# A change to a kernel

A Trainium2 kernel in raw Bass. Each change is traced through the code before it is run; then its result is given, and at the end why.

## The inputs

From the reference program:

~~~python
kernel_name = 'mk_vit_tower_d1_tok_img1024_r4_061dac'
~~~

The reference program's inputs, by name, type and shape:

~~~text
x: float32 [32, 3, 96, 96]
L0_tok_W: float32 [256, 768]
L0_tok_b: float32 [256]
L0_tok_cls_token: float32 [1, 1, 256]
L0_tok_pos_enc: float32 [1, 37, 256]
L0_attn_Wq: float32 [256, 256]
L0_attn_Wk: float32 [256, 256]
L0_attn_Wo: float32 [256, 256]
L0_attn_U_b: float32 [256, 64]
L0_attn_V_b: float32 [256, 64]
L0_attn_W_b: float32 [256, 64]
L0_attn_bias_b: float32 [256]
L0_attn_U_t: float32 [256, 64]
L0_attn_V_t: float32 [256, 64]
L0_attn_W_t: float32 [256, 64]
L0_attn_X_t: float32 [256, 64]
L0_attn_bias_t: float32 [256]
L0_attn_alpha: float32 []
L0_ffn_w_router: float32 [256, 8]
L0_ffn_b_router: float32 [8]
L0_ffn_w1: float32 [8, 256, 1024]
L0_ffn_b1: float32 [8, 1024]
L0_ffn_w2: float32 [8, 1024, 256]
L0_ffn_b2: float32 [8, 256]
~~~

## The kernel

This version passes the check below. Parts that the changes do not touch are left out, as marked.

~~~python
import concourse.bass as bass
from concourse import mybir
from contextlib import ExitStack
import numpy as np
B, CH, IMG, PATCH = 32, 3, 96, 16
NP_ = IMG // PATCH
T = NP_ * NP_ + 1
N = B * T
D = 256
KD = D // 128
R = 64
NE, F = 8, 1024
KF = F // 128
CAP = max(1, int(1.25 * N / NE))
SLOT_TILES = 2
PAIRS = KF // 2
SL = CAP + CAP % 2
ST = 96
SIZES = [min(ST, SL - s * ST) for s in range(SLOT_TILES)]
TT = 128
NT = -(-N // TT)
LAST = N - (NT - 1) * TT
KP = CH * PATCH * PATCH // 128
GROUPS = [(0, 3), (3, 3), (6, 2), (8, 2)]
HELD = 1
BRIDGES = {('slots', 0): 2}
WARM_UP = 6
CHOICES = [(0, 6), (6, 4)]
ENDS = [0] + [-(-(t0 + n) * TT // T) for t0, n in GROUPS[:2]] + [B]
PATCHES = list(zip(ENDS[:-1], ENDS[1:]))
NP2 = T - 1
FIRST = PATCHES[0][1] * NP2
PIECES = [(0, 1), (1, 3), (3, KP)]
SPLIT = (1, 2)
PARTED = (0, 1)
INSIDE = KP // 2 - 1
GROUP = max(n for _, n in GROUPS) * TT
EVEN = max(GROUPS[g][1] for g in PARTED) * TT
WIDE = max(PATCHES[g][1] - PATCHES[g][0] for g in SPLIT) * NP2
EPS = 1e-5
VECS = T + 4
READ = NE + 1
FLOOR = -87.5
SC = NE * SLOT_TILES
PARTS = 3
ID_SUM = 2
ID_PARTS = ID_SUM + 1
EVEN_ROWS = 16
NOWHERE = 1000.0
def layout(*widths):
    ends = np.cumsum(widths)
    return [slice(int(e - w), int(e)) for w, e in zip(widths, ends)]
C_ID, C_SCALE, C_NEG, C_IOTA, C_IDS, C_TRASH, C_EPS = layout(128, T, TT, SL + 1, ID_SUM * NT, SC, 1)
A_WQ, A_WK, A_WO, A_V, A_W, A_U, A_X = layout(KD * D, KD * D, KD * D, *(4 * [KD * 2 * R]))
# ... lines 55 to 68 left out
def even_runs(rows):
    whole = rows // EVEN_ROWS * EVEN_ROWS
    return [(0, whole), (whole, rows)] if whole < rows else [(0, rows)]
def blocks(a):
    return a.reshape(-1, 128, a.shape[-1]).transpose(1, 0, 2).reshape(128, -1)
def vit_block(nc, first, patches, const, vectors, attn, w1, w2, b2_rows, xrows, out):
    f32r = mybir.dt.float32r
    f32, bf16, i32, u32 = mybir.dt.float32, mybir.dt.bfloat16, mybir.dt.int32, mybir.dt.uint32
    ALU, ACT, AX = mybir.AluOpType, mybir.ActivationFunctionType, mybir.AxisListType
    with ExitStack() as ctx:
        def sb(name, shape, dt=f32):
            return ctx.enter_context(nc.sbuf_tensor(name, shape, dt))
        def sem(name):
            return ctx.enter_context(nc.semaphore(name))
# ... lines 83 to 88 left out
        eps_col = cst[:, C_EPS]
        def wide(ap, k=KD):
            return ap.rearrange("p (k n) -> p k n", k=k)
        def grid(row, tiles, k, n, p=TT):
            return row.rearrange("p (a b n) -> p a b n", a=1, b=1).broadcast_to((p, tiles, k, n))
        def spread(per_choice, tiles, n, p=TT):
            return per_choice.rearrange("p t (k a) -> p t k a", a=1).broadcast_to((p, tiles, 2, n))
# ... lines 96 to 101 left out
        att = sb("att", [128, A_X.stop])
# ... lines 103 to 106 left out
        patch_t = sb("patch_t", [128, KP * (B * NP2 - FIRST)])
        split = [sb(f"split{i}", [128, max(KF * D, KP * width)], f32r) for i, width in enumerate((D, D, WIDE, WIDE))]
        tok_h, tok_l = (wide(t[:, 0:KP * D], KP) for t in split[:2])
        patch_h, patch_l = (wide(t[:, 0:KP * WIDE], KP) for t in split[2:])
        w2_h, w2_l = ([wide(split[i][:, 0:KF * D], KF) for i in pair] for pair in ((0, 2), (1, 3)))
        h_t = sb("h_t", [128, KD, N])
        h2_t = sb("h2_t", [128, KD, N])
        xn_t = [sb(f"xn_t{q}", [128, KD, GROUP]) for q in range(2)]
# ... lines 115 to 119 left out
        h2 = sb("h2", [TT, NT, D])
        onehot = sb("onehot", [TT, NT, SL])
        rows_in = [sb(f"rows_in{q}", [ST, SLOT_TILES, D]) for q in range(2)]
        def held(i, k):
            return first_t[:, :, :].rearrange("p k d -> p (k d)")[:, i * SL:(i + k) * SL].rearrange("p (k s) -> p k s", k=k)
        hid, buf_t = held(0, KF), [held(KF, KD), held(KF + KD, KD)]
        hid_hl = sb("hid_hl", [128, KF, 2, SL], f32r)
        flat_parts = hid_hl[:, :, :, :].rearrange("p f a s -> p (f a s)")
        xn_parts = {0: [wide(flat_parts[:, i * KD * EVEN:(i + 1) * KD * EVEN]) for i in range(2)],
                    1: [wide(t[:, :, :].rearrange("p k n -> p (k n)")[:, 0:KD * EVEN]) for t in (patch_h, patch_l)]}
        out_t, out_low = held(KF + 2 * KD, KD), held(KF + 3 * KD, KD)
        out_s = [sb(f"out_s{q}", [ST, SLOT_TILES, D]) for q in range(2)]
        w1_s = [wide(w, KD) for w in (sb("w1_even", [128, KD * F])[:, :], patch_t[:, 0:KD * F])]
        w2_s = [wide(w, KF) for w in (sb("w2_even", [128, KF * D])[:, :], patch_t[:, KD * F:KD * F + KF * D])]
        m_a = sb("m_a", [128, KD, 2 * R])
        m_c = sb("m_c", [128, KD, 2 * R])
        m_h, m_l = (sb(n, [128, 3, KD, 2 * R], f32r) for n in ("m_h", "m_l"))
        uw = sb("uw", [128, D])
        u_scale = sb("u_scale", [128, 1])
        bias_s = sb("bias_s", [128, KD])
        bias_o = sb("bias_o", [128, KD])
        table = sb("table", [128, KD, T])
        wr_c = sb("wr_c", [128, KD, READ])
        read_s = sb("read_s", [TT, NT, READ])
        squares = sb("squares", [TT, NT])
        mean_mat = sb("mean_mat", [128, 128])
# ... lines 146 to 186 left out
        ps = ctx.enter_context(nc.psum_tensor("ps", [128, 8 * 512], f32))
        def bank(b):
            return ps[:, b * 512:(b + 1) * 512]
        MARKS_BANK = 6
        DOWN_BANKS = (4, 7)
# ... lines 192 to 199 left out
        patch_used = sem("patch_used")
        psum_filled = sem("psum_filled")
        dve_drained = sem("dve_drained")
        act_drained = sem("act_drained")
        dve_step = sem("dve_step")
        var_ready, std_ready = sem("var_ready"), sem("std_ready")
        means_read, squared = sem("means_read"), sem("squared")
        stats1_ready, stats2_ready = sem("stats1_ready"), sem("stats2_ready")
        rows_stored = [sem(f"rows_stored{g}") for g in range(len(GROUPS))]
        out_stored = sem("out_stored")
        added = sem("added")
        out_free = sem("out_free")
        below_ready, exp_ready = sem("below_ready"), sem("exp_ready")
        coef_ready = sem("coef_ready")
        chosen_ready = sem("chosen_ready")
        w1_in = [sem(f"w1_in{q}") for q in range(2)]
        w2_in = [sem(f"w2_in{q}") for q in range(2)]
        onehot_ready, picked = sem("onehot_ready"), sem("picked")
        places_known, rows_marked = sem("places_known"), sem("rows_marked")
        marks_ready, marks_looked, src_ready, dst_ready = (
            sem(n) for n in ("marks_ready", "marks_looked", "src_ready", "dst_ready"))
        gathered = [sem(f"gathered{q}") for q in range(2)]
        in_turned, buf_ready, half_ready = sem("in_turned"), sem("buf_ready"), sem("half_ready")
        up_done, hid_ready, down_done, out_t_ready = (
            sem(n) for n in ("up_done", "hid_ready", "down_done", "out_t_ready"))
        out_turned, out_s_ready = sem("out_turned"), sem("out_s_ready")
        logits_read, biases_ready = sem("logits_read"), sem("biases_ready")
        slots_known = sem("slots_known")
        w2_high, w2_split = sem("w2_high"), sem("w2_split")
        hid_high, hid_split, low_read = sem("hid_high"), sem("hid_split"), sem("low_read")
        prepared = sem("prepared")
        last_b2_in = sem("last_b2_in")
        A, B_, C, E = range(len(GROUPS))
        UNITS = [("proj", A, 0), ("mac", 0, 2), ("uw", 0, 1), ("norm1", A, 0), ("proj", B_, 3), ("norm1", B_, 3),
                 ("xn_t", A, 1), ("proj", C, 2), ("a", A, 0), ("norm1", C, 1), ("xn_t", B_, 3), ("zc", A, 2),
                 ("zc", B_, 3), ("xn_t", C, 1), ("a", B_, 2), ("norm1", E, 1), ("zc", C, 3), ("y", A, 0), ("y", B_, 2),
                 ("xn_t", E, 1), ("norm2", A, 0), ("zc", E, 1), ("a", E, 3), ("norm2", B_, 2), ("a", C, 1), ("y", E, 3),
                 ("y", C, 1), ("norm2", E, 3), ("norm2", C, 1), ("slots", 0, 0), ("pick", 0, 2), ("slots", 1, 0),
                 ("pick", 1, 2)]
        PLACE = {(kind, n): u for u, (kind, n) in enumerate(unit[:2] for unit in UNITS if unit[0] != "pick")}
        PICK_SLOT = 2
        DVE_ORDER = [("proj", A), ("uw", 0), ("proj", B_), ("stats1", B_), ("xn_low", A), ("rstd1", B_), ("proj", C),
# ... lines 242 to 245 left out
        ACT_ORDER = [("mac", 0), ("root1", A), ("norm1", A), ("xn_high", A), ("m_high", 0), ("root1", B_), ("norm1", B_),
# ... lines 247 to 250 left out
        POOL_ORDER = (A, B_, C)
        EARLY = [("stats1", A), ("rstd1", A)]
        LAST_READ = {"proj": "proj", "uw": "uw", "zc": "sums", "a": "prod", "y": "add_up", "slots": "count",
                     "mac": "mac", "norm1": "norm1"}
        def last_read(kind, n):
            if kind == "xn_t":
                return ("xn_low", n) if n in PARTED else ("xn_copy", n)
            if kind == "norm2":
                return max(("rows2", n), ("keep2", n), key=ACT_ORDER.index)
            return LAST_READ[kind], n
        READS = [last_read(kind, n) for kind, n, _ in UNITS if kind != "pick"]
        READS += [step for step in ACT_ORDER if step[0] in ("rows2", "keep2") and step not in READS]
        DVE_READS = [step for step in DVE_ORDER if step in READS]
        ACT_READS = [step for step in ACT_ORDER if step in READS]
        def drained(eng, kind, n):
            done(eng, last_read(kind, n))
        def done(eng, step):
            if step in DVE_READS:
                eng.wait_ge(dve_drained, DVE_READS.index(step) + 1)
            else:
                eng.wait_ge(act_drained, ACT_READS.index(step) + 1)
        def nth(order, kinds, step):
            return [s for s in (EARLY if order is DVE_ORDER else []) + order if s[0] in kinds].index(step) + 1
        def slot(kind, n):
            s = next(unit[2] for unit in UNITS if unit[:2] == (kind, n))
            return ps[:, s * 1024:(s + 1) * 1024]
        def slots_at(n):
            return slot("slots", n)[0:TT, 0:CHOICES[n][1] * NE]
        pick_slot = wide(ps[:, PICK_SLOT * 1024:(PICK_SLOT + 1) * 1024])[:, :, 0:SL]
        def filled(eng, kind, n):
            eng.wait_ge(psum_filled, PLACE[kind, n] + 1)
            return slots_at(n) if kind == "slots" else slot(kind, n)
        def rows_of(t):
            return TT if t < NT - 1 else LAST
        def patch_cols(g):
            a, b = PATCHES[g]
            return KP * (a * NP2 - FIRST), KP * (b * NP2 - FIRST)
        def tile_parts(a, b):
            return [(TT, a, b)] if b < NT else [(TT, a, NT - 1), (LAST, NT - 1, NT)]
        def group_cols(g):
            t0, n = GROUPS[g]
            return t0 * TT, min(N, (t0 + n) * TT)
        def group_width(g):
            c0, c1 = group_cols(g)
            return c1 - c0
        def patch_width(g):
            return (PATCHES[g][1] - PATCHES[g][0]) * NP2
        def raw_patches(g):
            return wide(patch_t[:, slice(*patch_cols(g))], KP)
        block = ctx.enter_context(nc.Block())
        @block.sync
        def _(sp):
            for i, (a, b) in enumerate(PIECES):
                w = D + FIRST
                sp.dma_start(first_t[:, a:b].rearrange("p k d -> p (k d)"), first[:, a * w:b * w]).then_inc(first_in[i], 16)
            sp.dma_start(vecs[:, :], vectors).then_inc(vec_in, 16)
            sp.dma_start(att[:, :], attn).then_inc(attn_in, 16)
            for g in range(1, len(PATCHES)):
                c0, c1 = patch_cols(g)
                sp.dma_start(patch_t[:, c0:c1], patches[:, c0:c1]).then_inc(patch_in[g], 16)
                if g == 1:
                    sp.dma_start(cst[:, :], const).then_inc(const_in, 16)
            def load_w1(e, q):
                sp.dma_start(w1_s[q], w1[e].rearrange("(k p) f -> p k f", p=128)).then_inc(w1_in[q], 16)
            def load_w2(e, q):
                sp.dma_start(w2_s[q], w2[e].rearrange("(k p) d -> p k d", p=128)).then_inc(w2_in[q], 16)
            for e in range(2):
                if e == 1:
                    sp.wait_ge(psum_filled, PLACE["proj", len(PATCHES) - 1] + 1)
                load_w1(e, e)
                load_w2(e, e)
            sp.wait_ge(pool_set, 2)
            for s, size in enumerate(SIZES):
                sp.dma_start(out[N + s * ST:N + s * ST + size], zeros[0:size, :]).then_inc(out_stored, 16)
            def store_rows(dram, rows, t0, n, stored):
                whole = n - (t0 + n == NT)
                for a, b in even_runs(TT):
                    sp.dma_start(dram[t0 * TT:(t0 + whole) * TT].rearrange("(t p) d -> p t d", p=TT)[a:b],
                                 rows[a:b, t0:t0 + whole]).then_inc(stored, 16)
                if whole < n:
                    for a, b in even_runs(LAST):
                        sp.dma_start(dram[N - LAST + a:N - LAST + b], rows[a:b, NT - 1]).then_inc(stored, 16)
            for step in ACT_ORDER:
                if step[0] == "rows2":
                    done(sp, step)
                    store_rows(xrows, xn, *GROUPS[step[1]], rows_stored[step[1]])
                elif step[0] == "keep2":
                    done(sp, step)
                    store_rows(out, h2, *GROUPS[step[1]], out_stored)
            sp.wait_ge(gathered[1], 16 * SLOT_TILES)
            for n in range(len(GROUPS)):
                drained(sp, "a", n)
            sp.dma_start(last_b2, b2_rows).then_inc(last_b2_in, 16)
            with sp.Fori(0, NE // 2 - 1) as i:
                for q in range(2):
                    e = 2 * i + q + 2
                    sp.wait_ge(up_done, (e - 1) * PAIRS)
                    load_w1(e, q)
                    sp.wait_ge(down_done, (e - 1) * KD)
                    load_w2(e, q)
            sp.wait_ge(added, NE * 16 * SLOT_TILES)
        @block.gpsimd
        def _(pool):
            pool.memset(mean_mat[:, :], 1.0 / D).then_inc(pool_set, 1)
            pool.memset(zeros[:, :], 0.0).then_inc(pool_set, 1)
            pool.memset(u_scale[:, :], 1.0).then_inc(pool_set, 1)
            pool.memset(ones[:, :], 1.0).then_inc(pool_set, 1)
            pool.memset(logit[:, NT - 1:NT], 0.0).then_inc(pool_set, 1)
            def by_image(ap):
                return ap.rearrange("p (b t) -> p b t", t=T)
            images = by_image(same_image[:, :])
            pool.memset(images[:, :, 0:1], 0.0).then_inc(pool_set, 1)
# ... lines 363 to 383 left out
            def gather(e, q):
                if e > SLOT_TILES:
                    pool.wait_ge(in_turned, e - 2)
                for s in range(SLOT_TILES):
                    c = e * SLOT_TILES + s
                    pool.indirect_dma_start(
                        out=rows_in[q][0:SIZES[s], s, :], out_offset=None, in_=xrows[:, :],
                        in_offset=bass.IndirectOffsetOnAxis(ap=src_row[0:SIZES[s], c:c + 1], axis=0),
                    ).then_inc(gathered[q], 16)
            def add_out(e, q):
                if e == 0:
                    pool.wait_ge(out_stored, 16 * (len(SIZES) + len(GROUPS) * len(even_runs(TT)) + len(even_runs(LAST))))
                else:
                    pool.wait_ge(added, e * 16 * SLOT_TILES)
                pool.sem_inc(out_free, 1)
                for s in range(SLOT_TILES):
# ... lines 400 to 406 left out
            for g, (t0, n) in enumerate(GROUPS):
                pool.wait_ge(rows_stored[g], 16 * (len(even_runs(TT)) + (t0 + n == NT) * len(even_runs(LAST))))
            pool.memset(spare[:, :], 0.0)
            pool.wait_ge(src_ready, 1)
# ... lines 411 to 419 left out
        def _(act):
            def copy(dst, src):
                return act.activation(dst, src, ACT.Copy)
            def take_roots(kind, g):
                base, parts = (0 if kind == "root1" else NT), tile_parts(GROUPS[g][0], sum(GROUPS[g]))
                if kind == "root1":
                    act.wait_ge(var_ready, nth(DVE_ORDER, ("stats1",), ("stats1", g)))
                    for r, a, b in parts:
                        ins = act.activation(std[0:r, a:b], mv[0:r, a:b, 1], ACT.Sqrt, bias=eps_col[0:r])
                else:
                    act.wait_ge(squared, nth(ACT_ORDER, ("squares2",), ("squares2", g)))
                    for r, a, b in parts:
                        ins = act.activation(std[0:r, base + a:base + b], squares[0:r, a:b], ACT.Sqrt,
                                             bias=eps_col[0:r], scale=1.0 / D)
                ins.then_inc(std_ready, 1)
            def means2(g):
                t0, n = GROUPS[g]
                p = filled(act, "norm2", g)
                for r, a, b in tile_parts(t0, t0 + n):
                    raw = p[0:r, 3 * D + (a - t0) * READ:3 * D + (b - t0) * READ]
                    ins = copy(read_s[0:r, a:b], raw.rearrange("p (t e) -> p t e", e=READ))
                ins.then_inc(means_read, 1)
            def sum_squares(g):
                act.wait_ge(means_read, nth(ACT_ORDER, ("means2",), ("means2", g)))
                drained(act, "xn_t", g)
                p = slot("norm2", g)
                t0, n = GROUPS[g]
                for i in range(n):
                    t = t0 + i
                    r = rows_of(t)
                    ins = act.activation(xn[0:r, t], p[0:r, i * D:(i + 1) * D], ACT.Square, bias=read_s[0:r, t, NE:],
                                         scale=-1.0, accum_out=squares[0:r, t:t + 1])
                ins.then_inc(squared, 1)
            def normalise(p, g, base):
                t0, n = GROUPS[g]
                for i in range(n):
                    t = t0 + i
                    r = rows_of(t)
                    ins = act.activation(xn[0:r, t], p[0:r, i * D:(i + 1) * D], ACT.Identity,
                                         bias=nmr[0:r, base + t:base + t + 1], scale=rstd[0:r, base + t:base + t + 1])
                return ins
            def rows2(g):
                act.wait_ge(stats2_ready, nth(DVE_ORDER, ("rstd2",), ("rstd2", g)))
                normalise(slot("norm2", g), g, NT).then_inc(act_drained, 1)
            def keep2(g):
                p = slot("norm2", g)
                t0, n = GROUPS[g]
                whole = n - (t0 + n == NT)
                ins = copy(h2[:, t0:t0 + whole], p[0:TT, 0:whole * D].rearrange("p (t d) -> p t d", t=whole))
                if whole < n:
                    ins = copy(h2[0:LAST, NT - 1], p[0:LAST, whole * D:n * D])
                ins.then_inc(act_drained, 1)
# ... lines 472 to 476 left out
            def patches_high(g, inside=None):
                act.wait_ge(patch_in[g], 16)
                for k in range(KP):
                    if g != SPLIT[0] and k < KP - 1:
                        act.wait_ge(patch_used, (SPLIT.index(g) - 1) * (KP - 1) + k + 1)
                    elif g != SPLIT[0]:
                        act.wait_ge(psum_filled, PLACE["proj", g - 1] + 1)
                    copy(patch_h[:, k, 0:patch_width(g)], raw_patches(g)[:, k]).then_inc(patch_high, 1)
                    if k == inside:
                        act.wait_ge(const_in, 16)
                        take_roots("root1", A)
# ... lines 488 to 526 left out
            copy(buf_t[0][:, 1:], pick_slot[:, 1:]).then_inc(half_ready, 1)
            act.wait_ge(places_known, 1)
            act.activation(row_marks, at_q, ACT.Copy, scale=ids[:, 0:1]).then_inc(rows_marked, 1)
            def hidden(e, q, pair):
                if pair == 0:
                    act.wait_ge(biases_ready, e + 1)
                act.wait_ge(up_done, e * PAIRS + pair + 1)
                for f in (2 * pair, 2 * pair + 1):
                    ins = act.activation(hid[:, f, :], bank(pair)[:, (f % 2) * SL:(f % 2 + 1) * SL], ACT.Gelu,
                                         bias=b1_cur[q][:, f:f + 1])
                ins.then_inc(hid_ready, 1)
            def split_w2_high(e, q):
                act.wait_ge(w2_in[q], 8 * (e - q) + 16)
                for pair in range(PAIRS):
                    f = slice(2 * pair, 2 * pair + 2)
                    copy(w2_h[q][:, f], w2_s[q][:, f]).then_inc(w2_high, 1)
            def read_low(e):
                for k in range(KD):
                    act.wait_ge(down_done, e * KD + k + 1)
                    copy(out_low[:, k], bank(DOWN_BANKS[k])[:, SL:2 * SL]).then_inc(low_read, 1)
            def weigh(e, q):
                act.wait_ge(out_turned, e + 1)
                act.wait_ge(coef_ready, e + 1)
                act.wait_ge(out_free, e + 1)
                for s, size in enumerate(SIZES):
                    ins = act.activation(out_s[q][0:size, s, :], bank(6)[0:size, s * D:(s + 1) * D], ACT.Copy,
                                         scale=coef_cur[q][0:size, s:s + 1])
                ins.then_inc(out_s_ready, 1)
            for pair in range(PAIRS):
                hidden(0, 0, pair)
            split_w2_high(1, 1)
            with act.Fori(0, NE // 2 - 1) as i:
                for j in range(2):
                    e = 2 * i + 1 + j
# ... lines 561 to 571 left out
        def _(dve):
            steps = [0]
            def step(ins):
                steps[0] += 1
                ins.then_inc(dve_step, 1)
                dve.wait_ge(dve_step, steps[0])
            def stats1(g):
                t0, n = GROUPS[g]
                p = filled(dve, "norm1", g)
                for i in range(n):
                    r = rows_of(t0 + i)
                    ins = dve.bn_stats(bn[0:r, t0 + i], p[0:r, i * D:(i + 1) * D])
                step(ins)
                for i in range(n):
                    ins = dve.bn_aggr(mv[0:rows_of(t0 + i), t0 + i], bn[0:rows_of(t0 + i), t0 + i])
                ins.then_inc(var_ready, 1)
            def spread_rows(kind, g):
                base = 0 if kind == "rstd1" else NT
                dve.wait_ge(std_ready, nth(ACT_ORDER, ("root1", "root2"), ("root1" if kind == "rstd1" else "root2", g)))
                parts = tile_parts(GROUPS[g][0], sum(GROUPS[g]))
                for r, a, b in parts:
# ... lines 593 to 599 left out
                for r, a, b in parts:
                    mean = mv[0:r, a:b, 0] if kind == "rstd1" else read_s[0:r, a:b, NE]
                    ins = dve.scalar_tensor_tensor(nmr[0:r, base + a:base + b], mean, -1.0,
                                                   rstd[0:r, base + a:base + b], ALU.mult, ALU.mult)
                ins.then_inc(stats1_ready if kind == "rstd1" else stats2_ready, 1)
            dve.wait_ge(vec_in, 16)
            dve.wait_ge(pool_set, 7)
# ... lines 607 to 617 left out
            def patches_low(g, stats_behind=None, rest_behind=None):
                for k in range(KP):
                    dve.wait_ge(patch_high, SPLIT.index(g) * KP + k + 1)
                    w = patch_width(g)
                    dve.tensor_tensor(patch_l[:, k, 0:w], raw_patches(g)[:, k], patch_h[:, k, 0:w], ALU.subtract
                                      ).then_inc(patch_split, 1)
                    if k == stats_behind:
                        stats1(A)
                    if k == rest_behind:
                        spread_rows("rstd1", A)
            def set_prefix():
                dve.wait_ge(const_in, 16)
                dve.tensor_copy(neg_prefix[:, :], cst[0:TT, C_NEG]).then_inc(prepared, 1)
            def per_token(c, n):
                return c.rearrange("p (t a) -> p t a", a=1).broadcast_to((TT, NT, n))
            def choose(g):
# ... lines 634 to 636 left out
                top1 = top2[:, ts, 0:1].broadcast_to((TT, n, NE))
                dve.wait_ge(stats2_ready, max(nth(DVE_ORDER, ("rstd2",), ("rstd2", m)) for m, (first, _) in enumerate(GROUPS)
                                              if first in tiles))
                for t in tiles:
# ... lines 641 to 650 left out
            def add_up(n):
                c0, c1 = group_cols(n)
                p = filled(dve, "y", n)
                for k in range(KD):
                    ins = dve.scalar_tensor_tensor(h2_t[:, k, c0:c1], p[:, k * 512:k * 512 + c1 - c0], bias_o[:, k:k + 1],
                                                   h_t[:, k, c0:c1], ALU.add, ALU.add)
                ins.then_inc(dve_drained, 1)
            def slots_of(g):
                return slots_at(g).rearrange("p (t e) -> p t e", e=NE)
            def place(g):
                t0, n = CHOICES[g]
                ts = slice(t0, t0 + n)
                filled(dve, "slots", g)
                step(dve.scalar_tensor_tensor(place0[:, ts], slots_of(g)[:, :, 0], 1.0, chosen[:, ts, 0], ALU.add, ALU.mult))
                for t in range(t0, t0 + n):
                    dve.tensor_scalar(onehot[:, t], iota_slot[:, 1:SL + 1], place0[:, t:t + 1], None, ALU.is_equal
                                      ).then_inc(onehot_ready, 1)
            def count(g):
                t0, n = CHOICES[g]
                ts = slice(t0, t0 + n)
                dve.tensor_tensor(by_expert[:, ts], is_one[:, ts],
                                  slots_of(g).rearrange("p t (a e) -> p t a e", a=1).broadcast_to((TT, n, 2, NE)),
                                  ALU.mult).then_inc(dve_drained, 1)
            def know():
                drained(dve, "slots", len(CHOICES) - 1)
                dve.tensor_reduce(slot_of[:, :], by_expert[:, :], AX.X, ALU.add).then_inc(slots_known, 1)
# ... lines 677 to 689 left out
            def multiply(n):
                c0, c1 = group_cols(n)
                if n == E:
                    dve.wait_ge(z_summed, nth(DVE_ORDER, ("sums",), ("sums", n)))
                    dve.wait_ge(pool_step, 1)
                    step(dve.tensor_tensor(z_s[R:, c0:c1], z_run[R:, c0:c1], z_s[R:, c0:c1], ALU.mult))
                    drained(dve, "zc", n)
                    step(dve.tensor_tensor(prod[:, c0:c1], c_run[:, c0:c1], z_s[:, c0:c1], ALU.mult))
                else:
                    dve.wait_ge(scaled, POOL_ORDER.index(n) + 1)
                p = filled(dve, "a", n)
                dve.tensor_tensor(prod[:, c0:c1], p[:, 0:c1 - c0], prod[:, c0:c1], ALU.mult).then_inc(dve_drained, 1)
# ... lines 702 to 748 left out
            def marked(ins):
                steps[0] += 1
                ins.then_inc(dve_step, 1)
                return steps[0]
            def behind(n):
                dve.wait_ge(dve_step, n)
            def find_slots(a, b):
                if b == NT:
                    dve.wait_ge(pool_set, 10)
                for r, i, j in tile_parts(a, b):
                    if i < j:
                        dve.tensor_tensor(at_p[0:r, i:j], grid(iota_slot[0:r, 0:ST], j - i, 2, ST, r),
                                          spread(slot_p[0:r, i:j], j - i, ST, r), ALU.is_equal)
            def part_of(c):
                return marked(dve.tensor_copy(parts[:, :, :, c], weight[:, :, :]))
            def rest_after(c):
                return marked(dve.tensor_tensor(weight[:, :, :], weight[:, :, :], parts[:, :, :, c], ALU.subtract))
# ... lines 766 to 779 left out
            def take_in(e, q, first=False):
                if first:
                    dve.wait_ge(picked, 1)
                    src = pick_slot
                else:
                    dve.wait_ge(in_turned, e)
                    src = wide(bank(5)[:, 0:KD * SL])
                half = slice(0, 1 if first else KD)
                dve.tensor_copy(buf_t[q][:, half], src[:, half]).then_inc(buf_ready, 1)
                if not first:
                    load_biases(e, q)
            def load_biases(e, q):
                dve.tensor_copy(b1_cur[q][:, :], b1_t[:, bass.ds(e * KF, KF)])
                dve.tensor_copy(b2_cur[q][:, :], b2_t[:, bass.ds(e * KD, KD)]).then_inc(biases_ready, 1)
            def split_hidden(e):
                for pair in range(PAIRS):
                    f = slice(2 * pair, 2 * pair + 2)
                    dve.wait_ge(hid_ready, e * PAIRS + pair + 1)
                    dve.tensor_copy(hid_hl[:, f, 0], hid[:, f]).then_inc(hid_high, 1)
                    dve.wait_ge(hid_high, (e - 1) * PAIRS + pair + 1)
                    dve.tensor_tensor(hid_hl[:, f, 1], hid[:, f], hid_hl[:, f, 0], ALU.subtract).then_inc(hid_split, 1)
            def split_w2_low(e, q, pairs):
                for pair in pairs:
                    f = slice(2 * pair, 2 * pair + 2)
                    dve.wait_ge(w2_high, (e - 1) * PAIRS + pair + 1)
                    dve.tensor_tensor(w2_l[q][:, f], w2_s[q][:, f], w2_h[q][:, f], ALU.subtract).then_inc(w2_split, 1)
            def read_both(e, q):
                for k in range(KD):
                    dve.wait_ge(low_read, (e - 1) * KD + k + 1)
                    ins = dve.scalar_tensor_tensor(out_t[:, k, :], bank(DOWN_BANKS[k])[:, 0:SL], b2_cur[q][:, k:k + 1],
                                                   out_low[:, k], ALU.add, ALU.add)
                ins.then_inc(out_t_ready, 1)
            def read_out(e, q):
                for k in range(KD):
                    dve.wait_ge(down_done, e * KD + k + 1)
                    ins = dve.tensor_scalar(out_t[:, k, :], bank(DOWN_BANKS[k])[:, 0:SL], b2_cur[q][:, k:k + 1],
                                            None, ALU.add)
                ins.then_inc(out_t_ready, 1)
# ... lines 818 to 872 left out
            for e in range(2):
                dve.tensor_copy(coef_cur[e][:, :], coef[:, e * SLOT_TILES:(e + 1) * SLOT_TILES]).then_inc(coef_ready, 1)
            read_out(0, 0)
            split_w2_low(1, 1, range(PAIRS))
# ... lines 877 to 887 left out
            def last_coef(s, size):
                c = (NE - 1) * SLOT_TILES + s
                return coef[0:size, c:c + 1]
# ... lines 891 to 896 left out
            for s, size in enumerate(SIZES):
                dve.wait_ge(down_done, (NE - 1) * KD + s + 1)
                dve.scalar_tensor_tensor(out_s[1][0:size, s, :], bank(DOWN_BANKS[s])[0:size, 0:D], last_coef(s, size),
                                         last_bias[0:size, s], ALU.mult, ALU.add).then_inc(out_s_ready, 1)
        @block.tensor
        def _(pe):
            def look_up(dst):
                pe.wait_ge(marks_ready, 1)
                pe.wait_ge(rows_marked, 1)
                pe.wait_ge(pool_set, 10)
                for t in range(NT):
                    for k in range(2):
                        ins = pe.matmul(dst, at_p[:, t, k, :], marks[:, t, k].rearrange("p c q -> p (c q)"),
                                        start=t + k == 0, stop=t == NT - 1 and k == 1)
                ins.then_inc(marks_looked, 1)
            def pick(g):
                t0, c = CHOICES[g]
                if g == 0:
                    pick_tiles(range(t0, t0 + c - HELD), range(KD))
                    return
                pick_tiles(range(t0 - HELD, t0), range(KD))
                for k in range(KD):
                    pick_tiles(range(t0, t0 + c), [k]).then_inc(picked, 1)
            def pick_tiles(tiles, halves):
                for t in tiles:
                    for m, (first, _n) in enumerate(GROUPS):
                        if t == first:
                            done(pe, ("rows2", m))
                    pe.wait_ge(onehot_ready, t + 1)
                    for k in halves:
                        ins = pe.matmul(pick_slot[:, k, :], xn[:, t, k * 128:(k + 1) * 128], onehot[:, t, :],
                                        start=t == 0, stop=t == NT - 1)
                return ins
            def factor_product(dst, n, m, factor):
                products = [(factor, xn_t[n % 2])]
                if n in PARTED:
                    high, low = xn_parts[n]
                    products = [(m_h[:, m], high), (m_l[:, m], high), (m_h[:, m], low)]
                width = EVEN if n in PARTED else group_width(n)
                for i, (w, x) in enumerate(products):
                    for k in range(KD):
                        ins = pe.matmul(dst[:, 0:width], w[:, k, :], x[:, k, 0:width],
                                        start=i + k == 0, stop=i == len(products) - 1 and k == KD - 1)
                return ins
            def claim(u):
                before = [v for v in range(u) if UNITS[v][2] == UNITS[u][2]]
                if before and UNITS[u][:2] != ("pick", len(CHOICES) - 1):
                    drained(pe, *UNITS[before[-1]][:2])
# ... lines 945 to 947 left out
            def bridge(products, spare):
                for _ in range(products):
                    pe.matmul(spare, mean_mat[:, :], mean_mat[:, :], start=True, stop=True)
# ... lines 951 to 971 left out
            def turned_back(n):
                p = slot("xn_t", n)
                drained(pe, "norm1", n)
                t0, c = GROUPS[n]
                if n == E:
                    pe.wait_ge(pool_set, 9)
                for i in range(c):
                    for k in range(KD):
                        ins = pe.transpose(p[:, k * 512 + i * TT:k * 512 + (i + 1) * TT],
                                           xn[:, t0 + i, k * 128:(k + 1) * 128], ident)
                return ins
            for u, (kind, n, _slot) in enumerate(UNITS):
# ... lines 984 to 1009 left out
                elif kind == "proj":
                    nb = PATCHES[n][1] - PATCHES[n][0]
                    if n in SPLIT:
                        pe.wait_ge(tok_split, len(PIECES))
                        products = [(tok_h, patch_h), (tok_l, patch_h), (tok_h, patch_l)]
                        for k in range(KP):
# ... lines 1016 to 1022 left out
                            if (n, k) == (B_, INSIDE):
                                claim(PLACE["norm1", A])
                                rows_turned("norm1", A).then_inc(psum_filled, 1)
                            if (n, k) == (C, INSIDE):
                                claim(PLACE["norm1", B_])
                                rows_turned("norm1", B_).then_inc(psum_filled, 1)
                                claim(PLACE["xn_t", A])
                                turned_back(A).then_inc(psum_filled, 1)
                    else:
                        for i, (a, b) in enumerate(PIECES):
# ... lines 1033 to 1071 left out
                elif kind == "pick":
                    pick(n)
                    continue
                ins.then_inc(psum_filled, 1)
            def turn_in(e, q):
                pe.wait_ge(gathered[q], 16 * (e + q))
                for k in range(KD):
                    for s, size in enumerate(SIZES):
                        ins = pe.transpose(bank(5)[:, k * SL + s * ST:k * SL + s * ST + size],
                                           rows_in[q][0:size, s, k * 128:(k + 1) * 128], ident[0:size, 0:size])
                ins.then_inc(in_turned, 1)
            def up(e, q, pair, reused):
                if pair == 0:
                    pe.wait_ge(w1_in[q], 8 * (e - q) + 16)
                    pe.wait_ge(buf_ready, e + 1)
                if reused:
                    pe.wait_ge(hid_ready, (e - 1) * PAIRS + pair + 1)
                for f in (2 * pair, 2 * pair + 1):
                    for k in range(KD):
                        ins = pe.matmul(bank(pair)[:, (f % 2) * SL:(f % 2 + 1) * SL], w1_s[q][:, k, f * 128:(f + 1) * 128],
                                        buf_t[q][:, k, :], start=k == 0, stop=k == KD - 1)
                ins.then_inc(up_done, 1)
            def up_first():
                pe.wait_ge(w1_in[0], 16)
                for k, f in ((0, 0), (0, 2), (1, 0), (1, 2), (0, 1), (1, 1), (0, 3), (1, 3)):
                    if (k, f) == (0, 0):
                        pe.wait_ge(buf_ready, 1)
                    if (k, f) == (1, 0):
                        pe.wait_ge(half_ready, 1)
                    ins = pe.matmul(bank(f // 2)[:, (f % 2) * SL:(f % 2 + 1) * SL], w1_s[0][:, k, f * 128:(f + 1) * 128],
                                    buf_t[0][:, k, :], start=k == 0, stop=k == KD - 1)
                    if k == KD - 1 and f % 2:
                        ins.then_inc(up_done, 1)
            def down(e, q, d, blocks):
                for f in blocks:
                    if d == 0 and f % 2 == 0:
                        pe.wait_ge(hid_ready, e * PAIRS + f // 2 + 1)
                    ins = pe.matmul(bank(DOWN_BANKS[d])[:, 0:SL], w2_s[q][:, f, d * 128:(d + 1) * 128], hid[:, f, :],
                                    start=f == 0, stop=f == KF - 1)
                if blocks[-1] == KF - 1:
                    ins.then_inc(down_done, 1)
            def down_split(e, q, d, blocks):
                dst = bank(DOWN_BANKS[d])
                if blocks[0] == 0:
                    pe.wait_ge(out_t_ready, e)
                for f in blocks:
                    if d == 0 and f % 2 == 0:
                        pe.wait_ge(hid_split, (e - 1) * PAIRS + f // 2 + 1)
                    cols = slice(d * 128, (d + 1) * 128)
                    pe.matmul(dst[:, 0:2 * SL], w2_h[q][:, f, cols], hid_hl[:, f].rearrange("p a s -> p (a s)"),
                              start=f == 0, stop=False)
                    ins = pe.matmul(dst[:, 0:SL], w2_l[q][:, f, cols], hid_hl[:, f, 0], start=False, stop=f == KF - 1)
                if blocks[-1] == KF - 1:
                    ins.then_inc(down_done, 1)
            def turn_out(e):
                pe.wait_ge(out_t_ready, e + 1)
                for s, size in enumerate(SIZES):
                    for k in range(KD):
                        ins = pe.transpose(bank(6)[0:size, s * D + k * 128:s * D + (k + 1) * 128],
                                           out_t[:, k, s * ST:s * ST + size], ident)
                ins.then_inc(out_turned, 1)
            def down_rows(e, q, s):
                dst = bank(DOWN_BANKS[s])[0:SIZES[s], 0:D]
                if s == 0:
                    pe.wait_ge(out_t_ready, e)
                for f in range(KF):
                    high, low = (hid_hl[:, f, i, s * ST:s * ST + SIZES[s]] for i in range(2))
                    if s == 0 and f % 2 == 0:
                        pe.wait_ge(hid_high, (e - 1) * PAIRS + f // 2 + 1)
                    pe.matmul(dst, high, w2_h[q][:, f, :], start=f == 0, stop=False)
                    pe.matmul(dst, high, w2_l[q][:, f, :], start=False, stop=False)
                    if s == 0 and f % 2 == 0:
                        pe.wait_ge(hid_split, (e - 1) * PAIRS + f // 2 + 1)
                    ins = pe.matmul(dst, low, w2_h[q][:, f, :], start=False, stop=f == KF - 1)
                ins.then_inc(down_done, 1)
            def expert(e, q, first=False, last=False):
                if first:
                    up_first()
                else:
                    up(e, q, 0, True)
                    turn_out(e - 1)
                for pair in range(2 if first else 1, PAIRS - 1):
                    up(e, q, pair, not first)
                up(e, q, PAIRS - 1, not first)
                if first:
                    look_up(bank(MARKS_BANK)[0:ST, 0:(ID_PARTS + PARTS) * SC])
                    pe.wait_ge(w2_in[q], 8 * (e - q) + 16)
                    down(e, q, 0, range(KF))
                    down(e, q, 1, range(KF - 2))
                    turn_in(e + 1, 1 - q)
                    down(e, q, 1, range(KF - 2, KF))
                    return
                pe.wait_ge(w2_split, e * PAIRS)
                if last:
                    for s in range(SLOT_TILES):
                        down_rows(e, q, s)
                    return
                down_split(e, q, 0, range(KF - 2))
                turn_in(e + 1, 1 - q)
                down_split(e, q, 0, range(KF - 2, KF))
                down_split(e, q, 1, range(KF))
            for n in (C, E):
                drained(pe, "norm2", n)
            drained(pe, "slots", len(CHOICES) - 1)
            expert(0, 0, first=True)
            with pe.Fori(0, NE // 2 - 1) as i:
                for j in range(2):
                    expert(2 * i + 1 + j, 1 - j)
            expert(NE - 1, 1, last=True)
def kernel(x, L0_tok_W, L0_tok_b, L0_tok_cls_token, L0_tok_pos_enc, L0_attn_Wq, L0_attn_Wk, L0_attn_Wo,
# ... lines 1182 to 1186 left out
    def rows(*parts):
        return np.concatenate([np.asarray(p).reshape(-1, D) for p in parts])
    def wide(*parts):
        return np.concatenate([np.asarray(p) for p in parts], 1)
    feats = np.asarray(x).reshape(B, CH, NP_, PATCH, NP_, PATCH).transpose(1, 3, 5, 0, 2, 4).reshape(KP * 128, B, NP2)
# ... lines 1192 to 1208 left out
    args = [nc.dram_tensor(name, a.shape, f32, kind="ExternalInput").ap() for name, a in arrays.items()]
    args.append(nc.dram_tensor("xrows", (N, D), f32).ap())
    args.append(nc.dram_tensor("out_rows", (N + SL, D), f32, kind="ExternalOutput").ap())
# ... lines 1212 to 1215 left out
~~~

## The check

Each version is built for the chip and then run in the instruction-level simulator with its race detector on. The run must end, and the outputs must be finite and agree with the reference within bounds. A version can fail by a data race, a semaphore race, a deadlock, NaN or inf, wrong values, a read of memory that it has not written, or a refusal by the build. The simulator fills memory that was never written with NaN and refuses most reads of bytes that still belong to an earlier tile.

## Change 1, to the kernel above

~~~diff
--- before.py
+++ after.py
@@ -129,8 +129,11 @@
                     1: [wide(t[:, :, :].rearrange("p k n -> p (k n)")[:, 0:KD * EVEN]) for t in (patch_h, patch_l)]}
         out_t, out_low = held(KF + 2 * KD, KD), held(KF + 3 * KD, KD)
         out_s = [sb(f"out_s{q}", [ST, SLOT_TILES, D]) for q in range(2)]
-        w1_s = [wide(w, KD) for w in (sb("w1_even", [128, KD * F])[:, :], patch_t[:, 0:KD * F])]
-        w2_s = [wide(w, KF) for w in (sb("w2_even", [128, KF * D])[:, :], patch_t[:, KD * F:KD * F + KF * D])]
+        w1_first = wide(sb("w1_even", [128, KD * F])[:, :], KD)
+        w2_first = wide(sb("w2_even", [128, KF * D])[:, :], KF)
+        w1_s = [wide(w, KD) for w in (att[:, 0:KD * F], patch_t[:, 0:KD * F])]
+        w2_s = [wide(w, KF) for w in (h_t[:, :, :].rearrange("p k n -> p (k n)")[:, 0:KF * D],
+                                      patch_t[:, KD * F:KD * F + KF * D])]
         m_a = sb("m_a", [128, KD, 2 * R])
         m_c = sb("m_c", [128, KD, 2 * R])
         m_h, m_l = (sb(n, [128, 3, KD, 2 * R], f32r) for n in ("m_h", "m_l"))
@@ -214,6 +217,7 @@
         chosen_ready = sem("chosen_ready")
         w1_in = [sem(f"w1_in{q}") for q in range(2)]
         w2_in = [sem(f"w2_in{q}") for q in range(2)]
+        first_w1_in, first_w2_in = sem("first_w1_in"), sem("first_w2_in")
         onehot_ready, picked = sem("onehot_ready"), sem("picked")
         places_known, rows_marked = sem("places_known"), sem("rows_marked")
         marks_ready, marks_looked, src_ready, dst_ready = (
@@ -310,15 +314,15 @@
                 sp.dma_start(patch_t[:, c0:c1], patches[:, c0:c1]).then_inc(patch_in[g], 16)
                 if g == 1:
                     sp.dma_start(cst[:, :], const).then_inc(const_in, 16)
-            def load_w1(e, q):
-                sp.dma_start(w1_s[q], w1[e].rearrange("(k p) f -> p k f", p=128)).then_inc(w1_in[q], 16)
-            def load_w2(e, q):
-                sp.dma_start(w2_s[q], w2[e].rearrange("(k p) d -> p k d", p=128)).then_inc(w2_in[q], 16)
-            for e in range(2):
-                if e == 1:
-                    sp.wait_ge(psum_filled, PLACE["proj", len(PATCHES) - 1] + 1)
-                load_w1(e, e)
-                load_w2(e, e)
+            def load_w1(e, into, landed):
+                sp.dma_start(into, w1[e].rearrange("(k p) f -> p k f", p=128)).then_inc(landed, 16)
+            def load_w2(e, into, landed):
+                sp.dma_start(into, w2[e].rearrange("(k p) d -> p k d", p=128)).then_inc(landed, 16)
+            load_w1(0, w1_first, first_w1_in)
+            load_w2(0, w2_first, first_w2_in)
+            sp.wait_ge(psum_filled, PLACE["proj", len(PATCHES) - 1] + 1)
+            load_w1(1, w1_s[1], w1_in[1])
+            load_w2(1, w2_s[1], w2_in[1])
             sp.wait_ge(pool_set, 2)
             for s, size in enumerate(SIZES):
                 sp.dma_start(out[N + s * ST:N + s * ST + size], zeros[0:size, :]).then_inc(out_stored, 16)
@@ -330,6 +334,9 @@
                 if whole < n:
                     for a, b in even_runs(LAST):
                         sp.dma_start(dram[N - LAST + a:N - LAST + b], rows[a:b, NT - 1]).then_inc(stored, 16)
+            drained(sp, "uw", 0)
+            drained(sp, "mac", 0)
+            load_w1(2, w1_s[0], w1_in[0])
             for step in ACT_ORDER:
                 if step[0] == "rows2":
                     done(sp, step)
@@ -337,17 +344,21 @@
                 elif step[0] == "keep2":
                     done(sp, step)
                     store_rows(out, h2, *GROUPS[step[1]], out_stored)
-            sp.wait_ge(gathered[1], 16 * SLOT_TILES)
+            for n in range(len(GROUPS)):
+                drained(sp, "y", n)
+            load_w2(2, w2_s[0], w2_in[0])
+            def load_behind(e, q):
+                sp.wait_ge(up_done, (e - 1) * PAIRS)
+                load_w1(e, w1_s[q], w1_in[q])
+                sp.wait_ge(down_done, (e - 1) * KD)
+                load_w2(e, w2_s[q], w2_in[q])
+            load_behind(3, 1)
             for n in range(len(GROUPS)):
                 drained(sp, "a", n)
             sp.dma_start(last_b2, b2_rows).then_inc(last_b2_in, 16)
-            with sp.Fori(0, NE // 2 - 1) as i:
+            with sp.Fori(0, NE // 2 - 2) as i:
                 for q in range(2):
-                    e = 2 * i + q + 2
-                    sp.wait_ge(up_done, (e - 1) * PAIRS)
-                    load_w1(e, q)
-                    sp.wait_ge(down_done, (e - 1) * KD)
-                    load_w2(e, q)
+                    load_behind(2 * i + q + 4, q)
             sp.wait_ge(added, NE * 16 * SLOT_TILES)
         @block.gpsimd
         def _(pool):
@@ -536,7 +547,7 @@
                                          bias=b1_cur[q][:, f:f + 1])
                 ins.then_inc(hid_ready, 1)
             def split_w2_high(e, q):
-                act.wait_ge(w2_in[q], 8 * (e - q) + 16)
+                act.wait_ge(w2_in[q], 8 * (e + q))
                 for pair in range(PAIRS):
                     f = slice(2 * pair, 2 * pair + 2)
                     copy(w2_h[q][:, f], w2_s[q][:, f]).then_inc(w2_high, 1)
@@ -1082,7 +1093,7 @@
                 ins.then_inc(in_turned, 1)
             def up(e, q, pair, reused):
                 if pair == 0:
-                    pe.wait_ge(w1_in[q], 8 * (e - q) + 16)
+                    pe.wait_ge(w1_in[q], 8 * (e + q))
                     pe.wait_ge(buf_ready, e + 1)
                 if reused:
                     pe.wait_ge(hid_ready, (e - 1) * PAIRS + pair + 1)
@@ -1092,13 +1103,13 @@
                                         buf_t[q][:, k, :], start=k == 0, stop=k == KD - 1)
                 ins.then_inc(up_done, 1)
             def up_first():
-                pe.wait_ge(w1_in[0], 16)
+                pe.wait_ge(first_w1_in, 16)
                 for k, f in ((0, 0), (0, 2), (1, 0), (1, 2), (0, 1), (1, 1), (0, 3), (1, 3)):
                     if (k, f) == (0, 0):
                         pe.wait_ge(buf_ready, 1)
                     if (k, f) == (1, 0):
                         pe.wait_ge(half_ready, 1)
-                    ins = pe.matmul(bank(f // 2)[:, (f % 2) * SL:(f % 2 + 1) * SL], w1_s[0][:, k, f * 128:(f + 1) * 128],
+                    ins = pe.matmul(bank(f // 2)[:, (f % 2) * SL:(f % 2 + 1) * SL], w1_first[:, k, f * 128:(f + 1) * 128],
                                     buf_t[0][:, k, :], start=k == 0, stop=k == KD - 1)
                     if k == KD - 1 and f % 2:
                         ins.then_inc(up_done, 1)
@@ -1106,7 +1117,7 @@
                 for f in blocks:
                     if d == 0 and f % 2 == 0:
                         pe.wait_ge(hid_ready, e * PAIRS + f // 2 + 1)
-                    ins = pe.matmul(bank(DOWN_BANKS[d])[:, 0:SL], w2_s[q][:, f, d * 128:(d + 1) * 128], hid[:, f, :],
+                    ins = pe.matmul(bank(DOWN_BANKS[d])[:, 0:SL], w2_first[:, f, d * 128:(d + 1) * 128], hid[:, f, :],
                                     start=f == 0, stop=f == KF - 1)
                 if blocks[-1] == KF - 1:
                     ins.then_inc(down_done, 1)
@@ -1155,7 +1166,7 @@
                 up(e, q, PAIRS - 1, not first)
                 if first:
                     look_up(bank(MARKS_BANK)[0:ST, 0:(ID_PARTS + PARTS) * SC])
-                    pe.wait_ge(w2_in[q], 8 * (e - q) + 16)
+                    pe.wait_ge(first_w2_in, 16)
                     down(e, q, 0, range(KF))
                     down(e, q, 1, range(KF - 2))
                     turn_in(e + 1, 1 - q)
~~~

### Trace

1. The diff in order.
 - Views: `w1_even` and `w2_even` become `w1_first` and `w2_first`. `w1_s[0]` becomes `att[:, 0:2048]` and `w2_s[0]` the flat `h_t`, columns 0:2048. The odd views in `patch_t` stay.
 - Semaphores: `first_w1_in` and `first_w2_in` are added.
 - SP start: the loaders take a target and a semaphore; expert 0 goes to the first buffers, expert 1 to `w1_s[1]` and `w2_s[1]`.
 - SP middle: after `drained` of uw and mac, `load_w1(2)` goes into `att`, before the row stores.
 - SP tail: the `gathered[1]` wait is removed; the y drains, `load_w2(2)` and `load_behind(3, 1)` now stand before `last_b2`; the loop runs `NE // 2 - 2` trips from e = 4.
 - ACT and PE: waits become `8 * (e + q)`; `up_first`, `down` and the first expert's wait use the first buffers.

2. Shapes. KD*F = 2*1024 = 2048 and KF*D = 8*256 = 2048. `att` ends at 3*512 + 4*256 = 2560 columns, `h_t` has 2*1184 = 2368, so both views fit. Both are plain f32 SBUF, as `w1_even` was. DMA writes and PE reads of SBUF are legal. Two buffers are renamed and none is added, so no space sum is needed.

3. Counts on `w1_in` and `w2_in`. Queue 0 now carries experts 2, 4, 6: values 16, 32, 48; `8 * (e + 0)` asks for 16, 32, 48. Queue 1 carries 1, 3, 5, 7: values 16, 32, 48, 64; `8 * (e + 1)` asks for 16, 32, 48, 64. The SP loop has 8 // 2 - 2 = 2 trips: i = 0 gives e = 4, 5 and i = 1 gives 6, 7. With 1, 2, 3 ahead of it, each expert loads once. The PE loop calls `expert(2 * i + 1 + j, 1 - j)`, so e = 1 has q = 1 and e = 2 has q = 0, consistent.

4. Can two DMAs of one semaphore be in flight together? The Trainium skill's DMA page warns that a shared count can be filled by the later DMA's early engines. Load 4 of w1 waits `up_done` 12, expert 2's four pairs after experts 0 and 1; PE had passed `w1_in[0]` 16 before those. Load 4 of w2 waits `down_done` 6, after expert 2's down, which waited `w2_split`, itself behind ACT's wait on `w2_in[0]`. Load 3 waits `up_done` 8 and `down_done` 4, after expert 1. Each increment is therefore behind the previous waiter.

5. First bytes for expert 0: `load_w1(0, w1_first, first_w1_in)` is awaited in `up_first` by `pe.wait_ge(first_w1_in, 16)`; `first_w2_in` is awaited before `down(e, q, 0, range(KF))`. `down` is called only in the first branch, so its fixed `w2_first` suits its only caller. The later experts use `w1_s` in `up`, and `w2_h`/`w2_l` for down.

6. Does the early write to `att` meet a reader? Columns 0:2048 hold WQ, WK, WO, V, W; U and X lie above. The units named for those products are mac (place 1) and uw (place 2). `drained(sp, "uw", 0)` waits for DVE's PSUM read and `drained(sp, "mac", 0)` for ACT's, both following the last matmul of the unit. MATMULs complete in program order, per the skill's TensorE page, so those matmuls have read `att`. Later units use `m_a`, `m_c`, `m_h`, `m_l`, `uw` where printed. The operands inside mac and uw, and `constants`, are left out; no printed line reads `att` afterwards.

7. Does the load into `h_t` meet a reader? The printed reader is `add_up`, taking `h_t[:, k, c0:c1]`, with `dve_drained` incremented on its last instruction. SP waits `drained(sp, "y", n)` for all four groups. Norm1 transposes, if they read `h_t`, stand before the y units on PE: norm1 E is unit 15, y A unit 17, the last y is unit 26. The y fills, `psum_filled` and DVE carry that order to SP. Projection writes precede these reads too. `rows_turned` is partly left out; its position in UNITS is enough for norm1. Closed for all printed accesses.

8. The removed wait `sp.wait_ge(gathered[1], 32)` stood before `last_b2`, whose memory is not shown. Does anything replace it? `load_behind(3, 1)` waits `up_done` 8, which includes `up` of expert 1. Before it on PE, `turn_in(1)` waits `gathered[1]` at `16 * (1 + 1)` = 32. So SP reaches `last_b2` behind the same gathers, and the `a` drains still stand.

9. Can SP now hang? `load_behind(3, 1)` waits for experts 0 and 1. Expert 1 needs `w1_in[1]` 16 and `w2_in[1]` 16, both issued at the start, and gathers for 1 and 2 through `rows_stored`, issued in the ACT_ORDER loop ahead. `load_w2(2)` waits only on y, whose group work ends before the experts and needs nothing SP issues later; all row stores are already issued. `last_b2` moves behind expert 1: a wait for `last_b2_in` before that expert would hang, but `last_bias` is consumed in the final loop, beside `last_coef`, defined after the expert loop. Its exact wait line is left out; no printed line waits earlier.

10. Did the late load of expert 2 guard other buffers? `split_w2_high(2, 0)` writes `w2_h[0]`, which is `split[0]`, formerly `tok_h`. Its load now waits for the y drains, rather than for expert 0's down. Expert 0's down reads `w2_first` and `hid`, never `w2_h[0]`. The tok matmuls finished with the projections, ahead of `up_done` values ACT has waited on. DVE writes `w2_l[0]` (`split[1]`) behind `w2_high`. For e = 4, `w2_h[0]` is rewritten behind load 4, thus behind expert 2's down.

11. Does an earlier `w1_s[0]` let `up(2)` overrun a bank or `buf_t[0]`? `up` waits `buf_ready` 3 and `hid_ready` for the bank. `take_in(2)` waits `in_turned` 2, issued in expert 1 after expert 0's ups on PE. Those guards did not depend on the weight load.

12. Weighing: counts, first writes, reuse and the SP order all close. The riskiest new access is the DMA of expert 2's first weights into `att` during the attention phase, closed by `drained(sp, "uw", 0)` and `drained(sp, "mac", 0)`; a left-out late reader of `att` or `h_t` is the remaining doubt. The forecast is that the version passes.

Verdict before the run: it passes the check (chance of passing: 83 in 100).

### Result

The version failed with a data race.

~~~text
RaceCondition: Single-core race (core 0)
READ(att) without proper synchronization with prior op WRITE(att) that updates w1_in0 to 16, but this READ only waited on w1_in0 >= 0. The prior op is SDMA packets on HWDGE queue of SP (qSPDynamicHW) engines 0,1,2,3,4,5,6,7,8,9,10,11,12,13,14,15 (#14 on engine 0).
Prior Instruction I-70 :  SP DMACopy wait:S[act_drained]>=1 out=[dt.float32@att_set:[[2560, 128], [1024, 2], [1, 1024]]] in=[dt.float32@w1_set+524288:[[1024, 128], [131072, 2], [1, 1024]]] queue=qSPDynamicHW mode=Copy oob_is_err=True cce_op=AluOpType.bypass single_packet=False ant_dge_precooked=True  update:S[w1_in0]+=16
Current Instruction I-1530 :  PE Matmult out=[dt.float32@ps_set+1024:[[4096, 128], [1, 186]]] in=[dt.float32@first_t_set+1488:[[3912, 128], [1, 186]], dt.float32@att_set+512:[[2560, 128], [1, 128]]] start_tensor_calc=True stop_tensor_calc=False tile_size=(128, 128) tile_position=(0, 0) 
~~~

## Trying a fix

The message sets SP's write of `att` (I-70, `load_w1(2, w1_s[0], w1_in[0])`, raising `w1_in[0]` to 16) against a PE matmul that counted nothing on it. That matmul reads `att` from column 512, so f = 512 / 128 = 4 and k = 0, with `buf_t[0]` at 8 * 186 = 1488, into bank 2 at 1024. It is `up(0, 0, 2, False)`. `up_first` covers only f = 0 to 3; `expert` sends pairs 2 and 3 through `up`, which waits only for pair 0 and still reads `w1_s[q]`. The change moved `w1_s[0]` to `att` without redirecting these calls. Expert 0 needs `w1_first`, already awaited in `up_first`; a wait on `w1_in[0]` would leave it expert 2's weights. `down` already reads `w2_first`; no other printed place has the slip.

~~~diff
--- before.py
+++ after.py
@@ -1098,7 +1098,8 @@
                 if reused:
                     pe.wait_ge(hid_ready, (e - 1) * PAIRS + pair + 1)
+                weights = w1_s[q] if reused else w1_first
                 for f in (2 * pair, 2 * pair + 1):
                     for k in range(KD):
-                        ins = pe.matmul(bank(pair)[:, (f % 2) * SL:(f % 2 + 1) * SL], w1_s[q][:, k, f * 128:(f + 1) * 128],
+                        ins = pe.matmul(bank(pair)[:, (f % 2) * SL:(f % 2 + 1) * SL], weights[:, k, f * 128:(f + 1) * 128],
                                         buf_t[q][:, k, :], start=k == 0, stop=k == KD - 1)
                 ins.then_inc(up_done, 1)
~~~

`reused` is False only for expert 0's pairs 2 and 3, so these four f blocks now read `w1_first` behind `first_w1_in` 16, and `att` is first read as weights by expert 2 behind `w1_in[0]` 16. No count, wait or space changes. The remaining risk is a fault hidden so far: a left-out reader of `h_t`, or the later `last_b2` load meeting a left-out early wait. `last_bias` likely follows `last_coef`, so passing is likely. Chance of passing: 88 in 100.

The patched version passed the check.

The run confirms that, with expert 0's pairs 2 and 3 reading `w1_first`, no race or other failure is left in the check; the patched version was not run on a chip. The patch cures the fault, adds no wait and keeps the early load of expert 2 into `att`. The forecast's placing of `last_bias` rested on left-out lines; the pass fits it but does not show where `last_b2_in` is awaited.

## Why change 1 failed

A wait covers only what is ordered before the increments that it counts: each read of a buffer that SP loads must be ordered behind the completion of the load that filled it, by a wait of its own or by an earlier one. `up` puts its weight wait under `if pair == 0`, so its other pairs lean on an earlier wait in PE order. Before the change that was the wait of `up_first` on `w1_in[0]`, for the same `w1_even`. By the code a chip would be harmed (not run): even after the DMA lands, half of expert 0's hidden units use expert 2's weights.

The trace in hindsight. Step 5 went wrong by omission: "The later experts use `w1_s` in `up`" is true, but the step checked the callers of `down` and not those of `up`. The printed `range(2 if first else 1, PAIRS - 1)` and `up(e, q, PAIRS - 1, not first)` give two calls with e = 0, and `reused` False marks them.

Step 6 followed it: "no printed line reads `att` afterwards" is false, since those calls read `att` through `w1_s[0]`. Its drains order the DMA behind the attention readers but say nothing of this later reader.

Step 3's counts are right for experts 1 to 7, yet it did not ask which `up` calls skip the wait under `if pair == 0`. Step 12 ranked the right DMA as riskiest but closed it only against earlier readers; the left-out reader it doubted stood in printed lines. The counts in steps 2, 4, 7 and 8 hold.

To carry over. When a change moves one trip's operand to a buffer of its own, list every call made on that trip, helpers shared with later trips included, and check that each reads the new buffer behind its wait.
